# A change to a kernel

A Trainium2 kernel in raw Bass. Each change is traced through the code before it is run; then its result is given, and at the end why.

## The inputs

From the reference program:

~~~python
kernel_name = 'mk_adj_ffn_d2_adj_r2_33fd1d'
~~~

The reference program's inputs, by name, type and shape:

~~~text
x: float32 [128, 64, 128]
adj: float32 [128, 64, 64]
L0_gnn_weight: float32 [128, 128]
L0_gnn_bias: float32 [128]
L0_ffn_ln1_w: float32 [128]
L0_ffn_ln2_w: float32 [128]
L0_ffn_wq: float32 [128, 128]
L0_ffn_wk: float32 [64, 128]
L0_ffn_wv: float32 [64, 128]
L0_ffn_wo: float32 [128, 128]
L0_ffn_router_w: float32 [8, 128]
L0_ffn_w1: float32 [8, 341, 128]
L0_ffn_w2: float32 [8, 128, 341]
L0_ffn_w3: float32 [8, 341, 128]
L1_gnn_weight: float32 [128, 128]
L1_gnn_bias: float32 [128]
L1_ffn_router_w1: float32 [128, 64]
L1_ffn_router_b1: float32 [64]
L1_ffn_router_w2: float32 [64, 6]
L1_ffn_router_b2: float32 [6]
L1_ffn_expert_w1: float32 [6, 128, 128]
L1_ffn_expert_b1: float32 [6, 128]
L1_ffn_expert_w2: float32 [6, 128, 128]
L1_ffn_expert_b2: float32 [6, 128]
L1_ffn_expert_w3: float32 [6, 128, 128]
L1_ffn_expert_b3: float32 [6, 128]
~~~

## The kernel

This version passes the check below. Parts that the changes do not touch are left out, as marked.

~~~python
from contextlib import ExitStack
import numpy as np
import concourse.bass as bass
from concourse import mybir
P = 128
NB, NN, C = 128, 64, 128
TOK = NB * NN
TG = 4
GT = TG * P
NG = TOK // GT
GR = GT // NN
NH, HD = 4, 32
NE0, HID = 8, 341
# ... lines 14 to 16 left out
R = 2 * P
MB = TOK // R
REG = MB + 1
DUM = NE0 * REG
NBLK = (2 * TOK + NE0 * (R - 1)) // R
NDUM = NE0
ROWS = (DUM + NDUM) * R
# ... lines 24 to 47 left out
class Steps:
    def __init__(self, sem, names):
        self.sem, self.names = sem, names.split()
    def at(self, name, g):
        return g * len(self.names) + (self.names.index(name) + 1)
def signals(sem, names):
    return {n: sem(n) for n in names.split()}
# ... lines 55 to 58 left out
def build(nc, x, adj_t, gnn0_w, gnn0_b, ln1, ln2, wqkv, wo, router0, w13, w2, gnn1_w, gnn1_b,
# ... lines 60 to 63 left out
    V, S, T, G = nc.vector, nc.scalar, nc.tensor, nc.gpsimd
    SCALE = float(HD) ** -0.5
    slots_in = nc.dram_tensor("slots_in", (ROWS, C), f32, kind="Internal").ap()
    deg_dram = nc.dram_tensor("deg_dram", (TOK,), f32, kind="Internal").ap()
    slots_out = nc.dram_tensor("slots_out", (NBLK * R, C), f32, kind="Internal").ap()
    gates_dram = [nc.dram_tensor(f"gates_dram{i}", (NE1, GT), f32, kind="Internal").ap() for i in range(2)]
    def first(g):
        return isinstance(g, int) and g == 0
    def two_tiles(row):
        return slots_in[bass.ds(row, R), :].rearrange("(t p) c -> p t c", p=P)
    with ExitStack() as whole:
# ... lines 75 to 78 left out
        sb, sem = sb_in(whole), sem_in(whole)
        all_banks = whole.enter_context(nc.psum_tensor("banks", [P, 8 * 512], f32))
        banks = [all_banks[:, i * 512:(i + 1) * 512] for i in range(8)]
# ... lines 82 to 84 left out
        base_all, f2_all = sb("base_all", [P, NG * TG, C]), sb("f2_all", [P, NG * TG, C])
# ... lines 86 to 89 left out
        w2_sb = sb("w2_sb", [P, NE0 * KC * C])
        deg_all, deg_t, ld_deg = sb("deg_all", [P, NG * TG]), sb("deg_t", [NG * TG, P]), sem("ld_deg")
        table, due = sb("table", [1, 2, NBLK], i32), sb("due", [1, 8], i32)
        top_all = sb("top_all", [P, NG * TG, 8])
        flat = [sb(f"flat{i}", [P, TG, C]) for i in range(2)]
        zrow, slot_now0 = sb("zrow", [P, C]), [sb(f"slot_now{i}", [P, 2 * TG], u32) for i in range(2)]
        zero_fill, zero_fill2 = sem("zero_fill"), sem("zero_fill2")
# ... lines 97 to 102 stand in the diff
            adjn, halves = sb("adjn", [P, NG * TG, NN]), sb("halves", [P, 23])
            one_raw, one2, gb2 = sb("one_raw", [NN, P]), sb("one2", [NN, P], f32r), sb("gb2", [NN, P], f32r)
            rw, wq = sb("rw", [P, NE0]), sb("wq", [P, 512 + NN + NE0])
            trib, oneb = sb("trib", [P, P], bf16), sb("oneb", [P, P], bf16)
            identb, maskb = sb("identb", [P, P], bf16), sb("maskb", [P, NN], bf16)
            xn, tT, yn, yT, junk = (sb(n, [P, TG, C]) for n in ("xn", "tT", "yn", "yT", "junk"))
            adjt = [sb(f"adjt{i}", [P, TG, C]) for i in range(2)]
            hp = [sb(f"hp{i}", [P, TG, C]) for i in range(4)]
            hT = sb("hT", [P, GT])
            qk_cos, qk_sin, qk_rot = (sb(n, [P, 2, GT]) for n in ("qk_cos", "qk_sin", "qk_rot"))
            v_diag = sb("v_diag", [P, GR, 2, 66])
            sc, pr = sb("sc", [P, TG, NH, NN]), sb("pr", [P, TG, NH, NN])
            prT = sb("prT", [P, 2, TG, P])
            mhalf = sb("mhalf", [P, NG * TG])
            st_a, mv_a = sb("st_a", [P, NG * TG, 6]), sb("mv_a", [P, NG * TG, 2])
            var_a, rs_a, nm_a = (sb(n, [P, NG * TG]) for n in ("var_a", "rs_a", "nm_a"))
# ... lines 119 to 125 stand in the diff
            oh, ohr = ([sb(f"{n}{i}", [P, TG, 2, 8]) for i in range(2)] for n in ("oh", "ohr"))
            sel_all = sb("sel_all", [P, NG + 1, TG + 1, 8], bf16)
            full, cnti = sb("full", [1, 8]), sb("cnti", [P, 8], i32)
            LN = ((0,), (1,), (2, 3), (4, 5, 6), (7, 8, 9), (10, 11, 12), (13, 14, 15))
# ... lines 130 to 136 stand in the diff
            B_SC, B_PRT, B_Y, B_YT = 4, (6, 7), (0, 1), 1
            B_WO, B_RANK, B_COUNT = (0, 1), 4, 5
            B_DEG = 2
            Q_AT = 0
            DEEP = 7
            def in_order(*lists):
                for names in lists:
                    steps = Steps(sem("at_" + names.split()[0]), names)
                    for n in steps.names:
                        at[n], step_of[n] = steps.sem, steps
            def upto(n, groups):
# ... lines 148 to 154 stand in the diff
            def tiles(a, g):
                return a[:, g * TG:(g + 1) * TG]
            def two_banks(a, b, n):
                lo, hi = min(a, b), max(a, b)
                return all_banks[:, :].rearrange("p (b c) -> p b c", b=8)[:, lo:hi + 1:hi - lo, 0:n]
            wo_out = two_banks(B_WO[0], B_WO[1], 2 * (C + NE0)).rearrange("p j (t c) -> p j t c", t=2)
            y_out = two_banks(B_Y[0], B_Y[1], 2 * NH * 33).rearrange("p j (n e) -> p j n e", e=33)
            scored = all_banks[:, B_SC * 512:(B_SC + NH) * 512].rearrange("p (h c) -> p h c", h=NH)[:, :, 0:TG * NN].rearrange("p h (t s) -> p h t s", t=TG)
            with nc.Block() as block:
                @block.sync
                def _(sp):
                    def load_x(b):
                        for g in LN[b]:
                            sp.dma_start(base_all[:, g * TG:(g + 1) * TG, :], x[g * GT:(g + 1) * GT, :].rearrange("(t p) c -> p t c", p=P)).then_inc(ld_x[b], 16)
                    def load_adj(g):
                        if g < 2:
                            sp.wait_ge(zeroed, g + 1)
                        else:
                            sp.wait_ge(at["gnnT"], upto("gnnT", g - 1))
                        rows = adj_t[g * GT:(g + 1) * GT, :].rearrange("(t b m) n -> b m t n", b=2, m=NN)
# ... lines 175 to 177 left out
                    sp.dma_start(cst[:, :], consts).then_inc(ld_cst, 16)
                    load_adj(0)
                    load_x(1)
                    for dst, src in ((wq[:, 0:512 + NN], wqkv), (rw[:, :], router0), (wo_sb[:, 0:C], wo)):
                        sp.dma_start(dst, src).then_inc(ld_w, 16)
# ... lines 183 to 186 left out
                    sp.dma_start(w2_sb[:, :], w2).then_inc(ld_w2, 16)
                    sp.wait_ge(zeroed, 3)
                    for k in range(NDUM):
                        sp.dma_start(two_tiles((DUM + k) * R), zrow[:, :].unsqueeze(1).broadcast_to([P, 2, C])).then_inc(zero_fill, 16)
                    load_adj(3)
                    load_x(4)
                    for e in range(NE0):
                        sp.dma_start(two_tiles(e * REG * R), zrow[:, :].unsqueeze(1).broadcast_to([P, 2, C])).then_inc(zero_fill, 16)
# ... lines 195 to 197 left out
                    for g in range(5, NG):
                        load_adj(g)
                        if g == 8:
                            sp.dma_start(adjn[:, :, :], adj_t.rearrange("(t p) n -> p t n", p=P)).then_inc(ld_adjn, 16)
# ... lines 202 to 212 stand in the diff
                        G.memset(adjt[i][:, :, :], 0.0).then_inc(zeroed, 1)
                        if i == 0:
                            G.memset(mhalf[:, :], -0.5).then_inc(pool_w, 1)
                            G.memset(one_raw[:, :], 0.0).then_inc(pool_w, 1)
                            G.memset(halves[:, :], 0.0).then_inc(pool_w, 1)
                    G.memset(zrow[:, :], 0.0).then_inc(zeroed, 1)
                    pool.wait_ge(pool_w, 3)
                    pool.wait_ge(zeroed, 3)
                    G.memset(one_raw[0:1, :], 1.0).then_inc(pool_w, 1)
                    pool.wait_ge(pool_w, 4)
                    G.memset(halves[0:NN, 7:8], 1.0).then_inc(pool_w, 1)
                    pool.wait_ge(pool_w, 5)
                    G.memset(one_raw[NN // 2:NN // 2 + 1, :], 1.0).then_inc(pool_w, 1)
                    pool.wait_ge(pool_w, 6)
                    G.memset(halves[NN:P, 15:16], 1.0).then_inc(pool_w, 1)
                    pool.wait_ge(pool_w, 7)
                    G.memset(sel_all[:, 0, TG, :], 0.0).then_inc(pool_w, 1)
                    G.memset(v_diag[:, :, :, :], 0.0).then_inc(pool_w, 1)
                    pool.wait_ge(pool_w, 9)
                    G.memset(v_diag[0:NN, :, :, 32:33], 1.0).then_inc(pool_w, 1)
                    pool.wait_ge(pool_w, 10)
                    G.memset(v_diag[NN:P, :, :, 65:66], 1.0).then_inc(pool_w, 1)
                    pool.wait_ge(pool_w, 11)
                    def ln_pow(bs):
                        for b in bs:
                            pool.wait_ge(at["ln_var"], upto("ln_var", b + 1))
                            s = slice(LN[b][0] * TG, (LN[b][-1] + 1) * TG)
                            G.tensor_tensor(rs_a[:, s], var_a[:, s], mhalf[:, s], ALU.pow).then_inc(at["ln_pow"], 1)
                    def rstd1(g):
                        if g is not None:
                            pool.wait_ge(at["var1"], upto("var1", g + 1))
                            G.tensor_tensor(rs_b[:, g, :, :], var_b[:, g, :, :], mhalf[:, 0:2 * TG].rearrange("p (k t) -> p k t", k=2), ALU.pow).then_inc(at["rstd1"], 1)
                    def rms(g):
                        if g is not None:
# ... lines 247 to 253 stand in the diff
                                pool.wait_ge(at["flat"], upto("flat", g + 1))
                                pool.wait_ge(at["slot"], upto("slot", g + 1))
                            G.indirect_dma_start(
                                out=slots_in, out_offset=bass.IndirectOffsetOnAxis(ap=slot_now0[g % 2][:, n:n + 1], axis=0),
                                in_=flat[g % 2][:, n // 2, :], in_offset=None, bounds_check=ROWS - 1).then_inc(scattered[g % 2], 16)
                    def body(g, new):
                        ln_pow(new)
                        scatter(2, g[6])
                        scatter(5, g[6])
                        rms(g[5])
# ... lines 264 to 266 left out
                        rstd1(g[1])
# ... lines 268 to 272 left out
                def _(act):
                    for dst, src in ((gw[:, :], gnn0_w), (gb[:, :], gnn0_b.partition_broadcast(P)), (ln[:, 0:1], ln1), (ln[:, 1:2], ln2)):
                        act.dma_start(dst, src).then_inc(ld_v, 16)
                    S.preload_act_table(ACT.Exp)
                    def xn_(g):
                        if g is not None:
                            act.wait_ge(at["ln_nm"], upto("ln_nm", [b for b in range(len(LN)) if g in LN[b]][0] + 1))
                            if exists(g - 1):
                                act.wait_ge(at["gnnT"], upto("gnnT", g))
# ... lines 282 to 284 left out
                            last.then_inc(at["xn"], 1)
                    def tT_(g):
                        if g is not None:
                            act.wait_ge(at["gnnT"], upto("gnnT", g + 1))
                            if exists(g - 1):
                                act.wait_ge(at["gnn"], upto("gnn", g))
                            S.activation(tT[:, :, :], banks[B_GNNT][:, :], ACT.Copy).then_inc(at["tT"], 1)
                    def hp_(g):
                        if g is not None:
                            act.wait_ge(at["nmr"], upto("nmr", g + 1))
                            if exists(g - 4):
                                act.wait_ge(at["hT"], upto("hT", g - 3))
                                act.wait_ge(at["f2"], upto("f2", g - 3))
# ... lines 298 to 300 left out
                            last.then_inc(at["hp"], 1)
                    def hTc(g):
                        if g is not None:
                            act.wait_ge(at["hT"], upto("hT", g + 1))
                            if exists(g - 1):
                                act.wait_ge(at["v"], upto("v", g))
                            S.activation(hT[:, :], banks[B_HT][:, :], ACT.Copy).then_inc(at["hTc"], 1)
                    def vd(g):
                        if g is not None:
# ... lines 310 to 317 left out
                            S.activation(vg[0:NN, :, 0, :, 0:32], vp[0:NN], ACT.Copy)
                            S.activation(vg[NN:P, :, 0, :, 33:65], vp[0:NN], ACT.Copy)
                            S.activation(vg[0:NN, :, 1, :, 0:32], vp[NN:P], ACT.Copy)
                            S.activation(vg[NN:P, :, 1, :, 33:65], vp[NN:P], ACT.Copy).then_inc(at["vd"], 1)
                    def exp(g):
                        if g is not None:
                            act.wait_ge(at["sub"], upto("sub", g + 1))
                            if exists(g - 1):
                                act.wait_ge(at["prT"], upto("prT", g))
                            S.activation(pr[:, :, :, :], sc[:, :, :, :], ACT.Exp, scale=SCALE).then_inc(at["exp"], 1)
                    def prTc(g):
                        if g is not None:
                            act.wait_ge(at["prT"], upto("prT", g + 1))
                            if exists(g - 1):
                                act.wait_ge(at["y"], upto("y", g))
                            S.activation(prT[:, :, :, :].rearrange("p k t c -> p k (t c)"), two_banks(B_PRT[0], B_PRT[1], 512), ACT.Copy).then_inc(at["prTc"], 1)
                    def yTc(g):
                        if g is not None:
                            act.wait_ge(at["yT"], upto("yT", g + 1))
                            if exists(g - 1):
                                act.wait_ge(at["wo"], upto("wo", g))
                            S.activation(yT[:, :, :], banks[B_YT][:, :], ACT.Copy).then_inc(at["yTc"], 1)
                    def ssq(g):
                        if g is not None:
                            act.wait_ge(at["f2"], upto("f2", g + 1))
                            for t in range(TG):
                                n = g * TG + t
# ... lines 345 to 351 stand in the diff
                            for t in range(TG):
                                n = g * TG + t
# ... lines 354 to 375 stand in the diff
                def _(dve):
                    def bias_rows():
                        dve.wait_ge(ld_v, 16 * 4)
# ... lines 379 to 383 left out
                    def weights():
                        dve.wait_ge(ld_w, 16 * 3)
                        dve.wait_ge(ld_cst, 16)
# ... lines 387 to 389 left out
                        V.tensor_copy(oneb[:, :], cst[:, C_ONE:C_ONE + P]).then_inc(dve_w, 1)
# ... lines 391 to 394 left out
                    def router_rows():
                        dve.wait_ge(pe_t, 2)
                        V.tensor_copy(wo_sb[:, C:C + NE0], banks[5][:, P:P + NE0]).then_inc(dve_w, 1)
# ... lines 398 to 410 left out
                    def ln_nm(bs):
                        for b in bs:
                            dve.wait_ge(at["ln_pow"], upto("ln_pow", b + 1))
                            s = slice(LN[b][0] * TG, (LN[b][-1] + 1) * TG)
                            V.scalar_tensor_tensor(nm_a[:, s], mv_a[:, s, 0], -1.0, rs_a[:, s], ALU.mult, ALU.mult).then_inc(at["ln_nm"], 1)
                    def x1_(g):
                        if g is not None:
                            dve.wait_ge(at["gnn"], upto("gnn", g + 1))
# ... lines 419 to 506 left out
                            V.tensor_scalar(tiles(ssv, g), tiles(ss, g), 1.0 / C, 1e-6, ALU.mult, ALU.add).then_inc(at["ssv"], 1)
# ... lines 508 to 538 left out
                    def ssum(g):
# ... lines 540 to 570 left out
                    def scale_top(g0, g1):
                        dve.wait_ge(at["dtop"], upto("dtop", g1))
                        dve.wait_ge(at["rms"], upto("rms", g1))
                        s = slice(g0 * TG, g1 * TG)
                        V.tensor_tensor(top_all[:, s, :], top_all[:, s, :], rr2[:, s].unsqueeze(2).broadcast_to([P, (g1 - g0) * TG, 8]), ALU.mult).then_inc(dve_w, 1)
                    def body(g, new):
# ... lines 577 to 599 left out
                        if g[5] == NG - 1:
                            ssum(g[5])
# ... lines 602 to 615 left out
                        if g[6] == NG - 4:
                            scale_top(0, NG - 4)
                    sweep(body)
                    n = [0]
                    def link(ins):
# ... lines 621 to 627 stand in the diff
                    link(V.scalar_tensor_tensor(fill[:, :], banks[B_COUNT][0:1, 0:8], float(R), cst[0:1, C_BASE:C_BASE + 8], ALU.max, ALU.add))
                    link(V.tensor_scalar(cnti[:, :], banks[B_COUNT][:, 0:8], 1.0, float(R - 1), ALU.max, ALU.add))
# ... lines 630 to 635 stand in the diff
                        if g is not None:
                            if exists(g - 3):
                                pe.wait_ge(at["vd"], upto("vd", g - 2))
                                pe.wait_ge(at["vl"], upto("vl", g - 2))
                            elif exists(g - 1):
                                pe.wait_ge(at["tT"], upto("tT", g))
                            pe.wait_ge(ld_adj[g % 2], (g // 2 + 1) * 32)
                            pe.wait_ge(at["xn"], upto("xn", g + 1))
                            for t in range(TG):
                                last = T.matmul(banks[B_GNNT][:, t * P:(t + 1) * P], xn[:, t, :], adjt[g % 2][:, t, :], start=True, stop=True)
                            last.then_inc(at["gnnT"], 1)
                    def gnn(g):
                        if g is not None:
# ... lines 649 to 652 left out
                            if g == 0:
                                pe.wait_ge(ld_v, 16 * 4)
                                pe.wait_ge(dve_w, 3)
                            pe.wait_ge(at["tT"], upto("tT", g + 1))
                            T.matmul(banks[B_GNN][:, :], one2[0:NN // 2 + 1, :], gb2[0:NN // 2 + 1, :].unsqueeze(1).broadcast_to([NN // 2 + 1, TG, P]),
                                     start=True, stop=False)
                            for t in range(TG):
                                last = T.matmul(banks[B_GNN][:, t * P:(t + 1) * P], tT[:, t, :], gw[:, :], start=False, stop=t == TG - 1)
                            last.then_inc(at["gnn"], 1)
                    def hT_(g):
                        if g is not None:
# ... lines 664 to 667 left out
                            pe.wait_ge(at["hp"], upto("hp", g + 1))
                            for t in range(TG):
                                last = T.transpose(banks[B_HT][:, t * P:(t + 1) * P], hp[g % 4][:, t, :], ident)
                            last.then_inc(at["hT"], 1)
                    def project(g, n, bank, done):
                        pe.wait_ge(at["hTc"], upto("hTc", g + 1))
                        if g == 0:
                            pe.wait_ge(dve_w, 5)
                        T.matmul(banks[bank][:, :], wq[:, n * P:(n + 1) * P], hT[:, :], start=True, stop=True).then_inc(done, 1)
                    def pq(g):
# ... lines 678 to 683 left out
                    def pqs(g):
                        if g is not None:
                            project(g, 1, B_PQS, at["pqs"])
                    def pk(g):
# ... lines 688 to 693 left out
                    def pks(g):
# ... lines 695 to 711 left out
                    def scores(g):
# ... lines 713 to 738 left out
                    def y(g):
                        if g is not None:
                            if exists(g - 1):
                                pe.wait_ge(at["f2"], upto("f2", g))
                                pe.wait_ge(at["lg"], upto("lg", g))
                            if exists(g - 1):
                                pe.wait_ge(at["f2"], upto("f2", g))
                                pe.wait_ge(at["lg"], upto("lg", g))
                            pe.wait_ge(at["prTc"], upto("prTc", g + 1))
                            pe.wait_ge(at["vd"], upto("vd", g + 1))
# ... lines 749 to 755 left out
                    def yT_(g):
                        if g is not None:
                            pe.wait_ge(at["yn"], upto("yn", g + 1))
                            for t in range(TG):
                                last = T.transpose(banks[B_YT][:, t * P:(t + 1) * P], yn[:, t, :], ident)
                            last.then_inc(at["yT"], 1)
                    def wo_(g):
                        if g is not None:
                            if g == 0:
                                pe.wait_ge(dve_w, 11)
                            pe.wait_ge(at["yTc"], upto("yTc", g + 1))
                            w = C + NE0
                            for t in range(TG):
                                last = T.matmul(banks[B_WO[t // 2]][:, t % 2 * w:(t % 2 + 1) * w], yT[:, t, :], wo_sb[:, :], start=True, stop=True)
                            last.then_inc(at["wo"], 1)
                    def rank_(g):
                        if g is not None:
# ... lines 773 to 780 left out
                            else:
                                pe.wait_ge(at["ssum"], upto("ssum", g))
                            pe.wait_ge(at["sel"], upto("sel", g + 1))
                            bank = banks[B_RANK]
                            T.matmul(bank[:, 0:TG * 8], trib[:, :], sel_all[:, g, 0:TG, :].rearrange("p t e -> p (t e)"), start=True, stop=False)
                            T.matmul(bank[:, 0:TG * 8], oneb[:, :], sel_all[:, g, TG:TG + 1, :].broadcast_to([P, TG, 8]), start=False, stop=False)
                            for t in range(TG - 1):
                                last = T.matmul(bank[:, (t + 1) * 8:TG * 8], oneb[:, :],
                                                sel_all[:, g, t:t + 1, :].broadcast_to([P, TG - 1 - t, 8]), start=False, stop=t == TG - 2)
                            last.then_inc(at["rank"], 1)
                    def opening(n):
                        for k in range(n):
                            T.matmul(banks[B_SC][:, 0:P], zrow[:, :], zrow[:, :], start=True, stop=True)
                    def router_of_wo(step):
                        if step == 0:
                            pe.wait_ge(ld_w, 16 * 3)
                            T.transpose(banks[5][:, 0:P], wo_sb[:, 0:C], ident).then_inc(pe_t, 1)
# ... lines 798 to 810 stand in the diff
                            router_of_wo(1)
# ... lines 812 to 833 stand in the diff
                        if g[1] is not None and g[1] < 2:
                            opening(10)
                        if g[1] == 0:
                            router_of_wo(0)
                    pe.wait_ge(zeroed, 3)
                    opening(14)
                    pe.wait_ge(ld_cst, 16)
# ... lines 841 to 848 stand in the diff
            widths = (P, P, HIDP - 2 * P)
            xT_hi, xT_lo = sb("xT_hi", [P, 2, R], f32r), sb("xT_lo", [P, 2, R], f32r)
            w_hi, w_lo = sb("w_hi", [P, 2, 2 * HIDP], f32r), sb("w_lo", [P, 2, 2 * HIDP], f32r)
# ... lines 852 to 871 left out
            deg = [sb(f"deg{i}", [P, TG]) for i in range(2)]
            f3_hi = [sb(f"f3_hi{i}", [P, GT], f32r) for i in range(2)]
            f3_lo = [sb(f"f3_lo{i}", [P, GT], f32r) for i in range(2)]
            gate_bc = [f2_all[:, i * NE1 * TG:(i + 1) * NE1 * TG, :].rearrange("p (n t) c -> p n (t c)", n=NE1) for i in range(2)]
            ew1 = gate_bc[0][:, :, :].rearrange("p n t -> p (n t)")[:, 0:NE1 * C]
            x2a, x2, xn, xb, tT, f3, ob = (sb(n, [P, TG, C]) for n in ("x2a", "x2", "xn_c", "xb_c", "tT_c", "f3", "ob"))
# ... lines 878 to 893 left out
            z, zr, pk, dp, ep, e1 = sb("z_c", [P, TG]), sb("zr", [P, TG]), sb("pk", [P, TG, 2]), sb("dp", [P, TG]), sb("ep", [P, TG]), sb("e1", [P, TG])
# ... lines 895 to 903 left out
            ld_w, ld_adj = sem("ld_w1"), [sem(f"ld_adj_c{i}") for i in range(2)]
# ... lines 905 to 965 left out
            def pair(g, p):
                return (g // 2 + 1) * 16 if isinstance(g, int) else (g - p) * 8 + 16
            def stream(g, t):
                return base_all[:, bass.ds(g * TG + t, 1), :].rearrange("p o c -> p (o c)")
            with nc.Block() as block:
                @block.sync
                def _(sp):
                    row_reg = nc.alloc_register(mybir.EngineType.SP, "row")
                    def row_of(k):
                        sp.reg_load(row_reg, table[0:1, 1, bass.ds(k, 1)])
                        return sp.snap(row_reg, min_val=0, max_val=ROWS - R)
                    exp_reg = nc.alloc_register(mybir.EngineType.SP, "expert")
                    def expert_of(k):
                        sp.reg_load(exp_reg, table[0:1, 0, bass.ds(k, 1)])
                        return sp.snap(exp_reg, min_val=0, max_val=NE0 - 1)
                    def weights_of(e, k, u):
                        if live_prior(k, 4):
                            sp.wait_ge(w_lo_done, k - 3)
# ... lines 984 to 991 stand in the diff
                            else:
                                if isinstance(k, int) and k == NE0:
# ... lines 994 to 1004 stand in the diff
                        if live(k, 7):
                            sp.wait_ge(y_copied, k - 6)
                            sp.dma_start(slots_out[bass.ds((k - 7) * R, R), :].rearrange("(t p) c -> p t c", p=P),
                                         ys[:, (u - 7) % 2, :, :]).then_inc(st[(u - 7) % 2], 16)
                    def lda(g, p):
                        if g is not None:
# ... lines 1011 to 1014 left out
                            src = adj_t[bass.ds(g * GT, GT), :].rearrange("(t b m) n -> b m t n", b=2, m=NN)
# ... lines 1016 to 1027 left out
                    def store(g):
                        if g is not None:
                            sp.wait_ge(at["ob"], g + 1)
                            sp.dma_start(out[bass.ds(g * GT, GT), :].rearrange("(t p) c -> p t c", p=P), ob[:, :, :]).then_inc(stored, 16)
# ... lines 1032 to 1036 left out
                    def zero_rows(e):
                        row = sp.value_load(fill[0:1, e:e + 1], min_val=0, max_val=ROWS - R)
                        sp.dma_start(two_tiles(row), zrow[:, :].unsqueeze(1).broadcast_to([P, 2, C])).then_inc(zero_fill, 16)
                    def block_and_adj(k, u):
                        block_of(k, u)
# ... lines 1042 to 1047 stand in the diff
                    sweep(sp, body)
# ... lines 1049 to 1055 stand in the diff
                                in_=flat[1][:, n // 2, :], in_offset=None, bounds_check=ROWS - 1).then_inc(scattered[1], 16)
                            if n in (1, 3):
                                G.memset(adjt[n // 2][:, :, :], 0.0).then_inc(zeroed, 1)
                            elif n == 5:
                                G.memset(gate[:, :, :], 0.0).then_inc(zeroed, 1)
                    def weights():
                        G.memset(mhalf[:, :], -0.5).then_inc(padded, 1)
                        G.memset(rb2[:, :], -1e30).then_inc(zeroed, 1)
                        G.memset(eb3[:, :], 0.0).then_inc(zeroed, 1)
                        for i in range(2):
                            G.memset(gateS[i][:, :].bitcast(f32), 0.0).then_inc(zeroed, 1)
# ... lines 1067 to 1069 left out
                        for dst, src in ((gw[:, :], gnn1_w), (gb[:, :], gnn1_b.partition_broadcast(P)), (rw1[:, 0:RH], r1_w1), (rw1[:, RH:P], r1_w1),
# ... lines 1071 to 1078 left out
                            pool.dma_start(dst, src).then_inc(ld_w, 16)
                        pool.wait_ge(degrees, 1)
                        G.tensor_tensor(deg_all[:, :], deg_all[:, :], mhalf[:, :], ALU.pow).then_inc(prepared, 1)
                        pool.wait_ge(ld_w, 16 * NW)
                        for high, w in ((ew1_hi, ew1), (rw1_hi, rw1), (eb3_hi, eb3)):
                            G.tensor_copy(high[:, :], w[:, :]).then_inc(prepared, 1)
                        pool.wait_ge(prepared, 4)
                        for low, w, high in ((ew1_lo, ew1, ew1_hi), (rw1_lo, rw1, rw1_hi), (eb3_s, eb3, eb3_hi)):
                            G.tensor_tensor(low[:, :], w[:, :], high[:, :].bitcast(f32), ALU.subtract).then_inc(prepared, 1)
                        pool.wait_ge(prepared, 7)
                        G.tensor_copy(eb3_s[0:16, :], eb3_hi[0:16, :].bitcast(f32)).then_inc(prepared, 1)
                        pool.wait_ge(prepared, 8)
                    def gt(n, g, p):
                        if g is not None:
                            if n == 0:
# ... lines 1094 to 1101 left out
                                G.tensor_tensor(spare[:, :], mhalf[:, 0:1], mhalf[:, 0:1], ALU.add).then_inc(at["held"], 1)
# ... lines 1103 to 1106 left out
                            G.indirect_dma_start(out=rows[p][:, n, :], out_offset=None, in_=slots_out[0:filled(g) * R, :],
                                                 in_offset=bass.IndirectOffsetOnAxis(ap=slot_now[p][:, n:n + 1], axis=0),
                                                 bounds_check=filled(g) * R - 1).then_inc(gathered[p], 16)
                    def xb_(g):
                        if g is not None:
# ... lines 1112 to 1114 left out
                            G.tensor_tensor(xb[:, :, :], x2[:, :, :], gb[:, :].unsqueeze(1).broadcast_to([P, TG, C]), ALU.add).then_inc(at["xb"], 1)
                    def rstd0(g):
                        if g is not None:
                            pool.wait_ge(at["var0"], g + 1)
                            if has(g - 1):
                                pool.wait_ge(at["scale"], g)
                            G.tensor_tensor(rs_a[:, :], var_a[:, :], mhalf[:, 0:TG], ALU.pow).then_inc(at["rstd0"], 1)
                    def rstd1(g):
                        if g is not None:
# ... lines 1124 to 1126 left out
                            G.tensor_tensor(rs_b[:, :], var_b[:, :], mhalf[:, 0:TG], ALU.pow).then_inc(at["rstd1"], 1)
                    def body(g, p):
                        gt(7, g[1], p[1])
                        if isinstance(g[0], int) and g[0] == 2:
                            for n in range(4):
                                gt(n, 2, p[0])
                            rstd1(0)
# ... lines 1134 to 1137 left out
                        else:
                            rstd1(g[2])
                            gt(0, g[0], p[0])
                            gt(1, g[0], p[0])
                            xb_(g[1])
                            gt(2, g[0], p[0])
                            rstd0(g[1])
                            gt(3, g[0], p[0])
# ... lines 1146 to 1160 stand in the diff
                            act.wait_ge(h_done, k - 1)
                            act.wait_ge(w_lo_done, k - 1)
                        S.activation(w_hi[:, u % 2, :], w_raw[:, u, :], ACT.Copy).then_inc(w_hi_done, 1)
# ... lines 1164 to 1169 stand in the diff
                                act.wait_ge(h_done, k - 1)
                            S.activation(xT_hi[:, u % 2, :], banks[0][:, 0:R], ACT.Copy, scale=ln[:, 1:2]).then_inc(hi_done, 1)
                        if live(k, 1):
                            par = (u - 1) % 2
                            act.wait_ge(first_done, k)
                            if live_prior(k, 3):
                                act.wait_ge(prod_done, k - 2)
                            S.activation(act1[:, par, 0:2, :].rearrange("p c r -> p (c r)"), banks[1 + 3 * par][:, :], ACT.Silu).then_inc(silu_done, 1)
                            act.wait_ge(rest_done, k)
# ... lines 1179 to 1184 stand in the diff
                            reused(act, "b", n, g)
                            S.activation(h1[n % 3][:, :], banks[B_A[n]][:, :], ACT.Relu, bias=eb1[:, n:n + 1]).then_inc(per["ra"].sem, 1)
                    def rb(n, g):
                        if g is not None:
                            act.wait_ge(per["b"].sem, per["b"].at(f"b{n}", g))
                            reused(act, "m", n, g)
                            S.activation(h2[n % 3][:, :], banks[B_B[n]][:, :], ACT.Relu, bias=eb2[:, n:n + 1]).then_inc(per["rb"].sem, 1)
                    def tT_(g):
                        if g is not None:
                            act.wait_ge(at["aT"], g + 1)
                            if has(g - 1):
                                act.wait_ge(at["gnn"], g)
                            S.activation(tT[:, :, :], banks[B_AT][:, :], ACT.Copy).then_inc(at["tT"], 1)
                    def hi(g, p):
                        if g is not None:
# ... lines 1200 to 1202 left out
                            S.activation(f3_hi[p][:, :], banks[B_F3T][:, :], ACT.Copy).then_inc(at["hi"], 1)
                    def rhr(g):
                        if g is not None:
# ... lines 1206 to 1208 left out
                            S.activation(rhT[:, :], banks[B_RH][:, :], ACT.Relu, bias=rb1[:, :]).then_inc(at["rhr"], 1)
                    def etop_(g):
                        if g is not None:
                            act.wait_ge(router.sem, router.at("dtop", g))
                            if has(g - 1):
                                act.wait_ge(router.sem, router.at("pk", g - 1))
                            S.activation(etop[:, :, :], dtop[:, :, :], ACT.Exp).then_inc(at["etop"], 1)
                    def ep_(g):
                        if g is not None:
# ... lines 1218 to 1220 left out
                            S.activation(ep[:, :], dp[:, :], ACT.Exp).then_inc(at["ep"], 1)
                    def gTc(g, p):
                        if g is not None:
# ... lines 1224 to 1230 left out
                            S.activation(gateS[p][0:24, :], banks[B_GATET][0:24, :], ACT.Copy).then_inc(at["gTc"], 1)
# ... lines 1232 to 1263 left out
                def _(dve):
# ... lines 1265 to 1332 left out
                                V.tensor_copy(tT[:, t, :], banks[0][:, R:R + P]).then_inc(tile_tT if t < TG - 1 else at["tT"], 1)
# ... lines 1334 to 1424 left out
                    def scale(g, p):
# ... lines 1426 to 1428 left out
                            V.tensor_tensor(xscale[:, :], rs_a[:, :], deg_all[:, bass.ds(g * TG, TG)], ALU.mult).then_inc(at["scale"], 1)
# ... lines 1430 to 1538 left out
                            dve.wait_ge(router.sem, router.at("pk", g))
# ... lines 1540 to 1699 left out
                def _(pe):
# ... lines 1701 to 1715 left out
                            T.matmul(banks[0][:, R + P:R + 2 * P], tT[:, t - 1, :], gw[:, :], start=True, stop=True).then_inc(tile_gnn if t < TG else at["gnn"], 1)
# ... lines 1717 to 1765 left out
                    def fill_up(n):
                        for k in range(n):
                            T.matmul(banks[3][:, 0:2 * P], ident, cst[:, 0:2 * P], start=True, stop=True)
# ... lines 1769 to 1777 left out
                    def gnn(g):
# ... lines 1779 to 1882 left out
                    def body(g, p):
# ... lines 1884 to 1887 left out
                        gnn(later(g[0], 1))
# ... lines 1889 to 1907 left out
                        c(0, g[1])
                        a(1, g[0], p[0])
                    def block_and_first(k, u):
# ... lines 1911 to 1917 stand in the diff
    a = {k: np.ascontiguousarray(v) for k, v in inp.items()}
    half = HD // 2
    def swapped(w):
# ... lines 1921 to 1924 left out
    w13 = np.zeros((C, NE0, 2, HIDP), np.float32)
    w13[:, :, 0, :HID] = a["L0_ffn_w1"].transpose(2, 0, 1)
    w13[:, :, 1, :HID] = a["L0_ffn_w3"].transpose(2, 0, 1)
    w2 = np.zeros((NE0, KC * P, C), np.float32)
# ... lines 1929 to 1931 left out
    return dict(
# ... lines 1933 to 1937 left out
        wo=a["L0_ffn_wo"].T, router0=a["L0_ffn_router_w"].T,
        w13=w13.reshape(C, -1), w2=w2.reshape(NE0, KC, P, C).transpose(2, 0, 1, 3).reshape(P, -1),
# ... lines 1940 to 1957 left out
~~~

## The check

Each version is built for the chip and then run in the instruction-level simulator with its race detector on. The run must end, and the outputs must be finite and agree with the reference within bounds. A version can fail by a data race, a semaphore race, a deadlock, NaN or inf, wrong values, a read of memory that it has not written, or a refusal by the build. The simulator fills memory that was never written with NaN and refuses most reads of bytes that still belong to an earlier tile. The race detector takes semaphore waits and drains, with what follows from them, as order. Queue order serves between TensorE's matmuls and transposes, except in the row-tile case below; on another engine it does not order a compute instruction's write after an earlier compute instruction's read, whatever the distance. It also counts as data races, when nothing orders them, two engines on one PSUM bank and 32-partition quadrant, reads included; two matmuls from different row tiles of one tiling mode into one bank and quadrant; and two Pool instructions in which different Q7 cores both read or both write the same 16 partitions, the cores being counted from each operand's start partition. A wait on an engine's compute instruction covers its earlier compute instructions. Most reads of SBUF or PSUM bytes last written under another tensor's name are refused, padding included.

## Change 1, to the kernel above

~~~diff
--- before.py
+++ after.py
@@ -97,6 +97,8 @@
         scattered = [sem(f"scattered{i}") for i in range(2)]
         fill = sb("fill", [1, 8], i32)
         slots_f, nblk = sb("slots_f", [P, NG, 2 * TG]), sb("nblk", [P, 8])
+        rr2, deg_raw, deg_out, flat_last = sb("rr2", [P, NG * TG]), sb("deg_raw", [16, GT]), sem("deg_out"), sem("flat_last")
+        REST14 = (4, 2, 5, 1, 7)
         with ExitStack() as ctx:
             sb, sem = sb_in(ctx), sem_in(ctx)
             gw, gb, wo_sb, wo_n = sb("gw", [P, C]), sb("gb", [P, C]), sb("wo_sb", [P, C + NE0]), sb("wo_n", [P, C])
@@ -119,7 +121,7 @@
             st_b, mv_b = sb("st_b", [P, NG * TG, 6]), sb("mv_b", [P, NG * TG, 2])
             var_b, rs_b = sb("var_b", [P, NG, 2, TG]), sb("rs_b", [P, NG, 2, TG])
             nmr, inv_h, ratio = (sb(n, [P, NG * TG]) for n in ("nmr", "inv_h", "ratio"))
-            ss, ssv, rr2 = (sb(n, [P, NG * TG]) for n in ("ss", "ssv", "rr2"))
+            ss, ssv = (sb(n, [P, NG * TG]) for n in ("ss", "ssv"))
             mx, rden = sb("mx", [P, NH, TG]), sb("rden", [P, TG, NH])
             v_logits, lg, top, rank = ([sb(f"{n}{i}", [P, TG, 8]) for i in range(2)] for n in ("v_logits", "lg", "top", "rank"))
             topi, topf = [sb(f"topi{i}", [P, TG, 8], u32) for i in range(2)], [sb(f"topf{i}", [P, TG, 2]) for i in range(2)]
@@ -130,7 +132,7 @@
             LN_AT = (0, 1, 2, 3, 5, 6, 7)
             ld_x = [sem(f"ld_x{b}") for b in range(len(LN))]
             ld_adj = [sem(f"ld_adj{i}") for i in range(2)]
-            ld_w, ld_w2, ld_v, ld_cst, ld_adjn, deg_out = (sem(n) for n in ("ld_w", "ld_w2", "ld_v", "ld_cst", "ld_adjn", "deg_out"))
+            ld_w, ld_w2, ld_v, ld_cst, ld_adjn = (sem(n) for n in ("ld_w", "ld_w2", "ld_v", "ld_cst", "ld_adjn"))
             zeroed, dve_w, pool_w, dve_t, pe_t = (sem(n) for n in ("zeroed", "dve_w", "pool_w", "dve_t", "pe_t"))
             B_GNNT, B_GNN, B_HT, B_V = 3, 2, 2, 3
             B_PQ, B_PQS, B_PK, B_PKS = 4, 2, 5, 3
@@ -148,7 +150,7 @@
                 return step_of[n].at(n, groups - 1)
             at, step_of = {}, {}
             in_order("ln_st ln_mv ln_var ln_nm", "mv1 var1 nmr inv ratio", "max sub", "lg top topi topf oh sel rk ohr", "slotf slot dtop", "qks qkc qkr vl", "x1 st1",
-                     "pqs pks pq", *"ln_pow xn gnnT tT gnn rstd1 hp hT hTc pk v vd scores exp prT prTc y rden yn yT yTc wo f2 ssq ssv rms flat ssum rank deg degc".split())
+                     "pqs pks pq", *"ln_pow xn gnnT tT gnn rstd1 hp hT hTc pk v vd scores exp prT prTc y rden yn yT yTc wo f2 ssq ssv rms flat ssum rank deg".split())
             def sweep(body):
                 for i in range(NG + DEEP):
                     body([i - k if 0 <= i - k < NG else None for k in range(DEEP + 1)], [b for b in range(len(LN)) if LN_AT[b] == i])
@@ -202,11 +204,6 @@
                     for e in range(4):
                         sp.dma_start(w_raw[:, e, :], w13[:, e * 2 * HIDP:(e + 1) * 2 * HIDP]).then_inc(ld_wr[e], 16)
                     sp.wait_ge(ld_w2, 16)
-                    sp.wait_ge(at["degc"], upto("degc", 1))
-                    for b in range(2):
-                        sp.dma_start(deg_dram.rearrange("(j t b n) -> b j t n", t=8, b=2, n=NN)[b], xn[8 * b:8 * b + 8, :, :].rearrange("j a (t n) -> j (a t) n", n=NN)).then_inc(deg_out, 16)
-                    sp.wait_ge(deg_out, 32)
-                    sp.dma_start(deg_t[:, :], deg_dram.rearrange("(t p) -> t p", p=P)).then_inc(ld_deg, 16)
                 @block.gpsimd
                 def _(pool):
                     for i in range(2):
@@ -247,7 +244,7 @@
                             pool.wait_ge(at["ssv"], upto("ssv", g + 1))
                             G.tensor_tensor(tiles(rr2, g), tiles(ssv, g), mhalf[:, 0:TG], ALU.pow).then_inc(at["rms"], 1)
                     def scatter(n, g):
-                        if g is not None and g < NG - 1:
+                        if g is not None and g < NG - 1 and not (g == NG - 2 and n in REST14):
                             if n == 0:
                                 if g == 0:
                                     pool.wait_ge(zero_fill, 16 * (NDUM + NE0))
@@ -345,7 +342,7 @@
                                 last = S.activation(junk[:, t, :], f2_all[:, n, :], ACT.Square, accum_out=ss[:, n:n + 1])
                             last.then_inc(at["ssq"], 1)
                     def flat_(g):
-                        if g is not None:
+                        if g is not None and g < NG - 1:
                             act.wait_ge(at["rms"], upto("rms", g + 1))
                             if exists(g - 2):
                                 act.wait_ge(scattered[g % 2], 16 * 2 * TG * (g // 2))
@@ -354,22 +351,22 @@
                                 last = S.activation(flat[g % 2][:, t, :], f2_all[:, n, :], ACT.Copy, scale=rr2[:, n:n + 1])
                             last.then_inc(at["flat"], 1)
                     def degc():
-                        act.wait_ge(at["gnnT"], upto("gnnT", NG))
                         act.wait_ge(at["deg"], upto("deg", 1))
-                        S.activation(xn[0:16, :, :].rearrange("p t c -> p (t c)"), banks[B_DEG][0:16, :], ACT.Copy).then_inc(at["degc"], 1)
+                        S.activation(deg_raw[:, :], banks[B_DEG][0:16, :], ACT.Copy)
                     def body(g, new):
                         hTc(g[5])
                         tT_(g[3])
                         exp(g[6])
                         hp_(g[4])
                         ssq(g[7])
+                        if g[7] == NG - 1:
+                            degc()
                         prTc(g[6])
                         xn_(g[2])
                         flat_(g[7])
                         vd(g[5])
                         yTc(g[6])
                     sweep(body)
-                    degc()
                     act.wait_ge(dve_w, 13)
                     S.activation(top_all[:, :, :], top_all[:, :, :], ACT.Exp)
                 @block.vector
@@ -621,7 +618,6 @@
                         n[0] += 1
                         ins.then_inc(dve_t, 1)
                         dve.wait_ge(dve_t, n[0])
-                    scale_top(NG - 4, NG)
                     dve.wait_ge(pe_t, 3)
                     link(V.tensor_scalar(full[:, :], banks[B_COUNT][0:1, 8:16], float(R), -16.0 * 2 * TG, ALU.is_ge, ALU.mult))
                     link(V.tensor_scalar(due[:, :], full[:, :], 16.0 * TG * NG, None, ALU.add))
@@ -630,6 +626,7 @@
                     link(V.tensor_scalar(cnti[:, :], cnti[:, :], 8, None, ALU.arith_shift_right))
                     link(V.tensor_copy(nblk[:, :], cnti[:, :]))
                     link(V.tensor_copy(table[:, 0, 0:8], cst[0:1, C_IOTA:C_IOTA + 8]))
+                    scale_top(NG - 4, NG)
                 @block.tensor
                 def _(pe):
                     def gnnT(g):
@@ -798,13 +795,13 @@
                         else:
                             pe.wait_ge(dve_w, 10)
                             T.matmul(banks[5][:, P:P + NE0], wo_n[:, :], wq[:, 512 + NN:], start=True, stop=True).then_inc(pe_t, 1)
-                    def deg_(j0):
+                    def deg_(j0, j1):
                         if j0 == 0:
                             pe.wait_ge(at["qks"], upto("qks", NG))
                             pe.wait_ge(ld_adjn, 16)
-                        for j in range(j0, j0 + 2):
+                        for j in range(j0, j1):
                             last = T.matmul(banks[B_DEG][0:16, :], halves[:, 7 - j:23 - j], adjn[:, 8 * j:8 * j + 8, :].rearrange("p t n -> p (t n)"), start=j == 0, stop=j == 7)
-                        if j0 == 6:
+                        if j1 == 8:
                             last.then_inc(at["deg"], 1)
                     def body(g, new):
                         if g[3] == 0:
@@ -812,22 +809,22 @@
                         pk(g[4])
                         prT_(g[5])
                         if g[5] == NG - 1:
-                            deg_(0)
+                            deg_(1, 3)
                         v(g[4])
                         gnn(g[2])
                         rank_(g[6])
                         y(g[5])
                         if g[5] == NG - 1:
-                            deg_(2)
+                            deg_(3, 5)
                         scores(g[4])
                         hT_(g[3])
                         yT_(g[5])
-                        if g[5] == NG - 1:
-                            deg_(4)
+                        if g[4] == NG - 1:
+                            deg_(0, 1)
                         gnnT(g[1])
                         wo_(g[5])
                         if g[5] == NG - 1:
-                            deg_(6)
+                            deg_(5, 8)
                         pqs(g[3])
                         pks(g[3])
                         pq(g[3])
@@ -841,8 +838,9 @@
                     sweep(body)
                     pe.wait_ge(at["sub"], upto("sub", NG))
                     pe.wait_ge(at["ssum"], upto("ssum", NG))
-                    T.matmul(banks[B_COUNT][:, 8:16], oneb[:, :], sel_all[:, NG - 1, TG, :], start=True, stop=True)
+                    T.matmul(banks[B_COUNT][:, 8:16], oneb[:, :], sel_all[:, NG - 2, TG, :], start=True, stop=True)
                     T.matmul(banks[B_COUNT][:, 0:8], oneb[:, :], sel_all[:, NG, TG, :], start=True, stop=True).then_inc(pe_t, 1)
+                    opening(6)
         with ExitStack() as ctx:
             sb, sem = sb_in(ctx), sem_in(ctx)
             xs, ys = sb("xs", [P, 4, 2, C]), sb("ys", [P, 2, 2, C])
@@ -984,8 +982,6 @@
                             sp.dma_start(w_raw[:, u, :], w13[:, bass.ds(e * (2 * HIDP), 2 * HIDP)]).then_inc(ld_wr[u], 16)
                     def block_of(k, u):
                         if live(k, 0):
-                            if isinstance(k, int) and k == 0:
-                                sp.wait_ge(scattered[0], 16 * TG * NG)
                             if isinstance(k, int) and k < NE0:
                                 value = sp.value_load(due[0:1, k:k + 1], min_val=16 * 2 * TG * (NG // 2 - 1), max_val=16 * TG * NG)
                                 row = k * REG * R
@@ -994,11 +990,13 @@
                                     sp.wait_ge(tabled, TABLE + 2)
                                     sp.wait_ge(zero_fill, 16 * (NDUM + NE0 + NE0 // 2))
                                     sp.wait_ge(zero_fill2, 16 * (NE0 // 2))
+                                    sp.wait_ge(scattered[0], 16 * TG * NG)
                                     sp.wait_ge(scattered[1], 16 * TG * NG)
                                 row = row_of(k)
                             if live_prior(k, 4):
                                 sp.wait_ge(xT_done, k - 3)
                             if isinstance(k, int) and k < NE0:
+                                sp.wait_ge(scattered[0], value)
                                 sp.wait_ge(scattered[1], value)
                             sp.dma_start(xs[:, u, :, :], slots_in[bass.ds(row, R), :].rearrange("(t p) c -> p t c", p=P)).then_inc(ld[u], 16)
                             weights_of(k if isinstance(k, int) and k < NE0 else expert_of(k), k, u)
@@ -1042,6 +1040,12 @@
                         if isinstance(k, int) and k in (3, 5):
                             zero_rows(k - 3)
                             zero_rows(k - 2)
+                        if isinstance(k, int) and k == 4:
+                            for b in range(2):
+                                sp.dma_start(deg_dram.rearrange("(j t b n) -> b j t n", t=8, b=2, n=NN)[b], deg_raw[8 * b:8 * b + 8, :].rearrange("j (t n) -> j t n", n=NN)).then_inc(deg_out, 16)
+                        if isinstance(k, int) and k == 6:
+                            sp.wait_ge(deg_out, 32)
+                            sp.dma_start(deg_t[:, :], deg_dram.rearrange("(t p) -> t p", p=P)).then_inc(ld_deg, 16)
                         if isinstance(k, int) and LOOPED < k <= LOOPED + 2:
                             lda(k - LOOPED - 1, k - LOOPED - 1)
                     blocks(sp, block_and_adj, 7)
@@ -1049,7 +1053,12 @@
                     sp.wait_ge(stored, 16 * NG)
                 @block.gpsimd
                 def _(pool):
-                    def last_group():
+                    def last_groups():
+                        for n in REST14:
+                            G.indirect_dma_start(
+                                out=slots_in, out_offset=bass.IndirectOffsetOnAxis(ap=slot_now0[0][:, n:n + 1], axis=0),
+                                in_=flat[0][:, n // 2, :], in_offset=None, bounds_check=ROWS - 1).then_inc(scattered[0], 16)
+                        pool.wait_ge(flat_last, 1)
                         for n in range(2 * TG):
                             G.indirect_dma_start(
                                 out=slots_in, out_offset=bass.IndirectOffsetOnAxis(ap=slot_now0[1][:, n:n + 1], axis=0),
@@ -1146,15 +1155,21 @@
                             gt(4, g[0], p[0])
                             gt(5, g[0], p[0])
                             gt(6, g[0], p[0])
-                    last_group()
+                    last_groups()
                     weights()
                     sweep(pool, body)
                 @block.scalar
                 def _(act):
                     S.preload_act_table(ACT.Silu)
-                    for e in range(NE0 // 2, NE0):
+                    def zero_rows(e):
                         row = act.value_load(fill[0:1, e:e + 1], min_val=0, max_val=ROWS - R)
                         act.dma_start(two_tiles(row), zrow[:, :].unsqueeze(1).broadcast_to([P, 2, C])).then_inc(zero_fill2, 16)
+                    def last_flat():
+                        act.wait_ge(scattered[1], 16 * 2 * TG * (NG // 2 - 1))
+                        for t in range(TG):
+                            n = (NG - 1) * TG + t
+                            last = S.activation(flat[1][:, t, :], f2_all[:, n, :], ACT.Copy, scale=rr2[:, n:n + 1])
+                        last.then_inc(flat_last, 1)
                     def weight_hi(k, u):
                         act.wait_ge(ld_wr[u], quarter(k, u))
                         if live_prior(k, 2):
@@ -1164,6 +1179,7 @@
                     def block_of(k, u):
                         if isinstance(k, int) and k == 0:
                             weight_hi(0, 0)
+                            last_flat()
                         if live(k, 0):
                             act.wait_ge(xT_done, k + 1)
                             if live_prior(k, 2):
@@ -1179,6 +1195,8 @@
                             S.activation(act1[0:widths[2], par, 2, :], banks[2 + 3 * par][0:widths[2], 0:R], ACT.Silu).then_inc(silu_rest, 1)
                         if live(k + 1, 0):
                             weight_hi(k + 1, (u + 1) % 4)
+                        if isinstance(k, int) and 1 <= k <= NE0 // 2:
+                            zero_rows(NE0 // 2 + k - 1)
                     def ra(n, g):
                         if g is not None:
                             act.wait_ge(per["a"].sem, per["a"].at(f"a{n}", g))
@@ -1911,7 +1929,7 @@
                         if isinstance(k, int) and k == NBLK + 1:
                             f3T(0)
                         block_of(k, u)
-                    fill_up(8)
+                    fill_up(5)
                     blocks(pe, block_and_first, 2)
                     sweep(pe, body)
 def laid_out(inp):
~~~

### Trace

1. Hunks in order.
- `rr2`, `deg_raw` [16, 512], `deg_out` and `flat_last` go to the `whole` scope; `REST14 = (4, 2, 5, 1, 7)` is new.
- `degc` leaves `in_order`, and the degree DMAs leave the first SP block.
- Pool leaves five of group 14's scatters for the second block, and ACT skips flat(15).
- `degc` moves to ACT's g[7]==15 and writes `deg_raw`, reading bank 2.
- `scale_top(NG - 4, NG)` moves to the end of the DVE block.
- `deg_` is cut as 0-1, 1-3, 3-5, 5-8; the first part moves to g[4]==15.
- The `full` matmul reads `sel_all[:, NG - 2, TG, :]`, and `opening(6)` follows it on bank 4.
- Second block: SP waits change, the degree DMAs sit at k==4 and 6, Pool runs `last_groups`, ACT runs `last_flat` and zero rows at k=1..4, and `fill_up` goes from 8 to 5.

2. Constants: TOK=8192, GT=512, NG=16, TG=4, R=256. One group gives 8 scatters, 128 counts. Each parity has 8 groups, so its full count is 1024. Seven groups make 896.

3. Are group 14's scatters complete in number? Block one keeps n=0, 3, 6 and `REST14` holds 1, 2, 4, 5, 7. That makes eight, so `scattered[0]` reaches 1024. Group 15 scatters n=0..7 in `last_groups`, giving 1024 on `scattered[1]`.

4. Can a count of 896 on `scattered[0]` be met by group 14 while group 12 is still in flight? flat_(14) waits `16 * 2 * TG * (g // 2)` = 896 before it writes `flat[0]`, and group 14's scatters follow flat(14). Group 12 has therefore landed. For parity 1, `last_flat` waits 896 before it writes `flat[1]`, and Pool waits `flat_last` before scattering. Both counts are unambiguous.

5. Does `due` match its new meaning? `sel_all[:, 0, TG]` is zeroed, and the total is read from index NG, so index NG-2 holds the sum over groups 0..13. If that is at least 256, the first 256 rows of the expert come from groups 0..13, and 896 on both semaphores covers them. Otherwise `due` is 1024 on both. SP now waits on both with `value`, and at k==NE0 both wait 1024. The values agree.

6. Does the second block deadlock? With `due`=1024 SP's k=0 needs Pool, Pool needs `flat_last`, and ACT reaches `last_flat` after `weight_hi(0, 0)`. That waits `ld_wr[0]`, whose DMA was issued in block one. ACT does not need SP's block 0 first. The chain ends.

7. Data of `last_flat`: it reads `f2_all` tiles 60..63 and `rr2`, both in `whole`. `ew1` overlays the first NE1 tiles of `f2_all`, and Pool issues its load in `weights()`, after `pool.wait_ge(flat_last, 1)`. `slot_now0[0]` has no later group of its parity. No printed writer disturbs these.

8. Zero rows: SP makes four at k=3 and 5, and ACT four at k=1..4 (e=4..7). SP waits `zero_fill2` for 64 at k==8, whereas ACT's k=4 needs only earlier loads. `fill` starts at max(count, R)+base, so these rows touch neither the scattered rows nor the first block. This is sound.

9. Degree matmuls on bank 2: at PE iteration 19, g[4]=15 and g[3], g[2] are None, so no later hT, gnn or pqs writes bank 2. `deg_(0, 1)` waits qks upto 16, the last read of pqs(15), which itself followed hTc(15). j runs 0, 1-2, 3-4, 5-7, with start only at 0 and stop only at 7. `if j1 == 8` signals. ACT's `degc` at iteration 22 follows ssq(15), hence wo(15), and PE issues `deg_(5, 8)` directly after wo_(15). There is no cycle.

10. `deg_raw` has shape [16, 512], and `j (t n) -> j t n` gives [8, 8, 64], the old layout. SP waits `deg_out` for 32 before reading `deg_dram`. The reader that waits `ld_deg` is in left-out lines; it must not come before PE's early blocks. That cannot be decided here. `degc` has no increment, and its reader stands in the next Block, as with the final exp of `top_all`.

11. `scale_top` at the end: it writes tiles 48..63 of `top_all`, increments `dve_w`, and ACT's exp waits `dve_w` 13. The linked instructions do not touch `top_all`. This is harmless.

12. `opening(6)` runs `T.matmul(banks[B_SC][:, 0:P], zrow, zrow, start=True...)`. B_SC is 4, and `B_WO, B_RANK, B_COUNT = (0, 1), 4, 5`. So it writes columns 0..127 of bank 4 on all partitions, while rank(15) sits in columns 0..31 of that bank. Who has read rank(15) by then?

13. The waits before the tail are sub upto 16 and ssum upto 16. sub(15) is the earlier user of bank 4. rank_(15) is PE iteration 21 (g[6]), and the waits printed for it are ssum upto 15 and sel upto 16. Its consumer is the DVE step `rk` of "lg top topi topf oh sel rk ohr". The tail contains no wait on `rk` or `ohr`.

14. Could ssum(15) follow rk(15) on DVE and so cover it? The printed line is `if g[5] == NG - 1: ssum(g[5])`, a special early call for the last group in iteration 20. rank_(15) is produced in PE iteration 21, so the matching rk(15) likely stands after this ssum. The rk body is left out, so its exact place is inferred from the skew. With that order ssum=16 says nothing of rk(15).

15. Run the end: PE issues rank_(15) in iteration 21; sub(15) is already signalled, and ssum(15) does not wait for rk(15). It then issues two small matmuls to bank 5 and six to bank 4. DVE meanwhile wakes on the rank signal and reads bank 4, columns 0..31. The Trainium skill's PSUM page says that a TensorE write and a VectorE read on one bank and quadrant need a semaphore between them. Nothing printed supplies one. The former tail wrote only bank 5, so this hazard is new. Zeros could also replace the ranks.

16. `fill_up(5)` only shortens a series of filler matmuls on bank 3. It removes no wait.

17. Weighing: the scatter split, `due`, the degree split and the DMA counts all close. The strongest fault is `opening(6)` writing bank 4 against DVE's read of rank(15), met at the end of the first block. The residual doubts are the hidden place of rk(15) relative to ssum(15), and the hidden `ld_deg` wait. The forecast is a data race on PSUM bank 4.

Verdict before the run: it fails with a data race (chance of passing: 36 in 100).

### Result

The version failed with a data race.

~~~text
PsumBankConflict: PSUM bank conflict (core 0): DVE READ(banks) and the earlier PE WRITE(banks) both use PSUM bank 4, partitions 0-31, and nothing orders them: the earlier instruction is PE instruction #1556 and engine DVE is only synchronized with PE instructions through #1548.
Prior Instruction I-4989 :  PE Matmult out=[dt.float32@banks_set+2048:[[4096, 128], [1, 128]]] in=[dt.float32@zrow_set:[[128, 128], [1, 128]], dt.float32@zrow_set:[[128, 128], [1, 128]]] start_tensor_calc=True stop_tensor_calc=True tile_size=(128, 128) tile_position=(0, 0) 
Current Instruction I-2886 : DVE TensorTensor wait:S[at_rank]>=16 out=[dt.float32@rank1_set:[[32, 128], [1, 32]]] in=[dt.float32@banks_set+2048:[[4096, 128], [1, 32]], dt.float32@cst_set+584:[[691, 128], [0, 4], [1, 8]]] op=AluOpType.add  update:S[at_lg]++1
~~~

## Trying a fix

Steps 12 to 15 found it: the PE write at 2048 is a matmul of `opening(6)` on bank 4, and the DVE read that waits `at_rank` >= 16 fills `rank1`, so it is rk(15). The tail must wait for `rk` of all 16 groups.

~~~diff
--- before.py
+++ after.py
@@ -841,4 +841,5 @@
                     T.matmul(banks[B_COUNT][:, 8:16], oneb[:, :], sel_all[:, NG - 2, TG, :], start=True, stop=True)
                     T.matmul(banks[B_COUNT][:, 0:8], oneb[:, :], sel_all[:, NG, TG, :], start=True, stop=True).then_inc(pe_t, 1)
+                    pe.wait_ge(at["rk"], upto("rk", NG))
                     opening(6)
         with ExitStack() as ctx:
~~~

The wait asks for 15 * 8 + 7 = 127 on the `lg` semaphore, so rk(15) has read bank 4 before the six matmuls write it. `pe_t` reaches 3 beforehand, so DVE cannot be held by this wait. The later ohr(15) increment likely follows rk(15) through a wait. The residual risk is a fault of the second block that this stop hid, above all the left-out reader of `ld_deg`. A pass is likely. Chance of passing: 82 in 100.

The patched version passed the check.

The pass confirms that ordering the six matmuls after rk(15) removes the conflict; the patched version was not run on a chip. The patch cures the fault and keeps every hunk of the change, but gives up the overlap of these matmuls with the DVE work up to rk(15). Another bank whose readers are done would also serve. That ohr(15) waits for rk(15) is a guess at left-out lines. The pass also clears the forecast's doubt about `ld_deg` for this check; no run tested that hunk alone.

## Why change 1 failed

The deciding rule stands in the message and in the Trainium skill's PSUM page: two engines on one bank and 32-partition quadrant need ordering, whatever columns they touch. Before the change the tail wrote only `B_COUNT`, bank 5, after these waits, so it left rank(15) in bank 4 alone; the waits themselves did not order that read.

A chip could be harmed too: by the PSUM page accesses that overlap in time raise `PSUM_COLLISION` and mostly give wrong reads, and `start=True` zeros could replace the ranks (not run).

The trace in hindsight. The forecast was right. Steps 12 to 15 decided it, and their conclusion holds.

Step 14 inferred the place of rk(15) from the skew, since its body is left out. The message confirms that it is unordered with the zero matmuls.

Step 10 left open the hidden reader that waits `ld_deg`. The patched version keeps that code and passes, which settles the doubt for the check, as it does for the scatter split and `due` in steps 3 to 6.

To carry over. When filler matmuls are appended after a loop, list every name that maps to their PSUM bank and check that the last access of each by another engine, in the quadrants they write, is ordered before them, by a wait on it or on something that follows it. A wait on one earlier user of the bank does not cover a later one.
